# A change to a kernel

A Trainium2 kernel in raw Bass. Each change is traced through the code before it is run; then its result is given, and at the end why.

## The inputs

The reference program's inputs, by name, type and shape:

~~~text
L0_attn_x: float32 [8, 256, 256]
L0_attn_time_decay: float32 [256]
L0_attn_time_first: float32 [256]
L0_attn_time_mix_k: float32 [256]
L0_attn_time_mix_v: float32 [256]
L0_attn_time_mix_r: float32 [256]
L0_attn_Wk: float32 [256, 256]
L0_attn_Wv: float32 [256, 256]
L0_attn_Wr: float32 [256, 256]
L0_attn_Wo: float32 [256, 256]
L0_ffn_gate_w: float32 [8, 256]
L0_ffn_gate_proj: float32 [8, 176, 256]
L0_ffn_up_proj: float32 [8, 176, 256]
L0_ffn_down_proj: float32 [8, 256, 176]
L1_attn_q_w: float32 [256, 256]
L1_attn_q_b: float32 [256]
L1_attn_k_w: float32 [256, 256]
L1_attn_k_b: float32 [256]
L1_attn_v_w: float32 [256, 256]
L1_attn_v_b: float32 [256]
L1_attn_o_w: float32 [256, 256]
L1_attn_o_b: float32 [256]
L1_ffn_w1: float32 [704, 256]
L1_ffn_w2: float32 [704, 256]
L1_ffn_w3: float32 [256, 704]
~~~

## The kernel

This version passes the check below. Parts that the changes do not touch are left out, as marked.

~~~python
from contextlib import ExitStack
import concourse.bass as bass
from concourse import mybir
P = 128
F32 = mybir.dt.float32
F32R = mybir.dt.float32r
U32 = mybir.dt.uint32
ALU = mybir.AluOpType
ACT = mybir.ActivationFunctionType
AX_X = mybir.AxisListType.X
B, T, C = 8, 256, 256
KC = C // P
NT = T // P
E, F = 8, 176
FE = P // E
NCH = F // FE
HID = 704
NF = -(-HID // P)
HEAD = 16
NH = C // HEAD
HK = NH // KC
KVW = P + HK
VW = C + HK
LN_EPS = 1e-5
Z_EPS = 1e-6
GAMMA_EPS = 1e-8
LOW = -1e38
MIX, U_COL, TD_COL, QB_COL = 0, 3, 4, 5
NVEC = 6
HDEPTH = 4
SDEPTH = 3
def rotating(c, depth, per_batch=NCH):
    if c >= depth:
        return depth
    back = [x for x in range(per_batch) if x % depth == c % depth][-1]
    return per_batch - back + c
def past(eng, sem, value):
    if isinstance(value, int) and value < 1:
        return
    eng.wait_ge(sem, value)
def build(nc, xT, x, vecs, rows, consts, mask, Wk, Wv, Wr, Wo, gate_w, w_gate, w_up, w_down,
          Wq3, Wk3, Wv3, Wo3, W1, W2, W3, out):
    ctx = ExitStack()
    with ctx:
        def sb(name, shape, dt=F32):
            return ctx.enter_context(nc.sbuf_tensor(name, shape, dt))
        def pb(name, shape):
            return ctx.enter_context(nc.psum_tensor(name, shape, F32))
        def sem(name):
            return ctx.enter_context(nc.semaphore(name))
# ... lines 51 to 78 left out
        vS = sb("vS", [P, KC, T])
        ra = sb("ra", [P, KC, T])
        rn = sb("rn", [P, KC, T])
        M = sb("M", [P, KC, 1 + T])
        AR = sb("AR", [P, 4, KC, T])
        V2 = sb("V2", [P, 2, KC, T])
        ND = sb("ND", [P, 2, KC, 1 + T])
# ... lines 86 to 95 left out
        TW = sb("TW", [P, T])
# ... lines 97 to 104 left out
        STAGE = KC * NCH * P
        arena = sb("arena", [P, 2 * STAGE])
# ... lines 107 to 110 left out
        U = KC * T
# ... lines 112 to 114 left out
        kt = arena[:, 3 * U:4 * U].rearrange("p (t c) -> p t c", t=NT)
        ke = arena[:, 4 * U:5 * U].rearrange("p (t c) -> p t c", t=NT)
        an = arena[:, 5 * U:6 * U].rearrange("p (t c) -> p t c", t=NT)
        x4 = arena[:, 6 * U:7 * U].rearrange("p (t c) -> p t c", t=NT)
        VX, KV, FB = 7 * U, 7 * U + NT * VW, 7 * U + NT * VW + KC * KVW
        vx = arena[:, VX:KV].rearrange("p (t c) -> p t c", t=NT)
        kvm = arena[:, KV:FB].rearrange("p (k c) -> p k c", k=KC)
        fb = arena[:, FB:FB + SDEPTH * T].rearrange("p (s t) -> p s t", s=SDEPTH)
        assert FB + SDEPTH * T <= 2 * STAGE
        zr = sb("zr", [P, NT, NH])
        xh = sb("xh", [P, KC, T], F32R)
        xl = sb("xl", [P, KC, T], F32R)
# ... lines 127 to 134 left out
        G = pb("G", [P, 2, 2, T])
        D = pb("D", [P, NT, C])
        Tb = pb("Tb", [P, KC, T])
        Q = pb("Q", [P, 3, 2 * T])
        O = pb("O", [P, NT, C])
# ... lines 140 to 142 left out
        in_gate, in_up, in_down, in_w12, in_w3 = map(sem, ("in_gate", "in_up", "in_down", "in_w12", "in_w3"))
        in_att, out_x4, att_hi_ok, att_lo_ok = map(sem, ("in_att", "out_x4", "att_hi_ok", "att_lo_ok"))
        preset, decay_e, wdec_ok, pads_ok = map(sem, ("preset", "decay_e", "wdec_ok", "pads_ok"))
        gate_hi_ok, gate_lo_ok = sem("gate_hi_ok"), sem("gate_lo_ok")
        up_hi_ok, up_lo_ok = sem("up_hi_ok"), sem("up_lo_ok")
        down_hi_ok, down_lo_ok = sem("down_hi_ok"), sem("down_lo_ok")
        wsum_ok, gamma_ok, thr_ok, w12a_ok, w12q_ok, w3a_ok, w3q_ok = map(
            sem, ("wsum_ok", "gamma_ok", "thr_ok", "w12a_ok", "w12q_ok", "w3a_ok", "w3q_ok"))
        dx_ok, mixk_ok, mix_ok, kp1_ok, kvr_ok, kS_ok, vS_ok, ra_ok, M_ok = map(
            sem, ("dx_ok", "mixk_ok", "mix_ok", "kp1_ok", "kvr_ok", "kS_ok", "vS_ok", "ra_ok", "M_ok"))
        lag_ok, ar_ok, exps_ok, ea_ok, v2_ok, nd_ok, t1_ok = map(
            sem, ("lag_ok", "ar_ok", "exps_ok", "ea_ok", "v2_ok", "nd_ok", "t1_ok"))
        nd2_ok, qq_ok, ln_ok, arg_ok, sr_ok, y_ok, o1_ok = map(
            sem, ("nd2_ok", "qq_ok", "ln_ok", "arg_ok", "sr_ok", "y_ok", "o1_ok"))
# ... lines 157 to 168 left out
        x2Tp_ok, x2h_ok, x2l_ok, x2b_ok, q_ok, k_ok, v_ok = map(
            sem, ("x2Tp_ok", "x2h_ok", "x2l_ok", "x2b_ok", "q_ok", "k_ok", "v_ok"))
        qt_ok, qe_ok, qp_ok, kt_ok, kc_ok, ke_ok, kp_ok, vx_ok = map(
            sem, ("qt_ok", "qe_ok", "qp_ok", "kt_ok", "kc_ok", "ke_ok", "kp_ok", "vx_ok"))
        kvp_ok, kvm_ok, at_ok, ze_ok, zr_ok, an_ok, anTp_ok, anh_ok, anl_ok, o3_ok = map(
            sem, ("kvp_ok", "kvm_ok", "at_ok", "ze_ok", "zr_ok", "an_ok", "anTp_ok", "anh_ok", "anl_ok", "o3_ok"))
        x3Tp_ok, x3h_ok, x3l_ok, f12_ok, th_ok, fx_ok, fh_ok, fl_ok, w3_ok = map(
            sem, ("x3Tp_ok", "x3h_ok", "x3l_ok", "f12_ok", "th_ok", "fx_ok", "fh_ok", "fl_ok", "w3_ok"))
        xT_v = xT.rearrange("(k p) (n t) -> n p k t", p=P, t=T)
        x_v = x.rearrange("n (t p) c -> n p t c", p=P)
        out_v = out.rearrange("n (t p) c -> n p t c", p=P)
        def batch_of(view, n):
            return view[bass.ds(n, 1)].rearrange("n p a b -> (n p) a b") if not isinstance(n, int) else view[n]
        def flat(w):
            return w[:, :, :].rearrange("p a b -> p (a b)")
        def chunked(w):
            return w.rearrange("(k p) d -> p k d", p=P)
        LOOP = (2, B - 2)
        def slots(eng, slot):
            for b in range(-2, LOOP[0]):
                slot(b, 0 <= b, 1 <= b, -1 <= b, True)
            with eng.Fori(*LOOP) as b:
                slot(b, True, True, True, True)
            for b in range(LOOP[1], B + 1):
                slot(b, b < B, True, b + 1 < B, b + 2 < B)
        def value_products(eng):
            for i, e in ((0, 1), (1, 3)):
                last = eng.tensor_tensor(V2[:, i, :, :], AR[:, e, :, :], vS[:, :, :], ALU.mult)
            last.then_inc(v2_ok, 1)
        block = ctx.enter_context(nc.Block())
        @block.sync
        def _(sp):
# ... lines 201 to 205 left out
            sp.dma_start(stage[0], w_gate).then_inc(in_gate, 16)
            def slot(b, experts, attn, rwkv, proj):
                if isinstance(b, int) and b == -2:
                    sp.wait_ge(mix_ok, 1)
# ... lines 210 to 212 left out
                    return
                if proj and not (isinstance(b, int) and b == -1):
                    sp.wait_ge(mix_ok, b + 2)
                    sp.dma_start(xs[:, :, 1:], batch_of(xT_v, b + 2)).then_inc(in_xT, 16)
                if rwkv:
                    if experts:
                        sp.wait_ge(x1k_ok, b + 1)
                        sp.wait_ge(x1Tp_ok, b + 1)
                    sp.dma_start(x1[:, :, :], batch_of(x_v, b + 1)).then_inc(in_x, 16)
                if isinstance(b, int) and b == -1:
# ... lines 223 to 227 left out
                    for i in range(3):
                        sp.dma_start(bias[:, i, :], rows[i:i + 1, :].broadcast_to([P, C])).then_inc(in_msk, 16)
                    sp.wait_ge(up_hi_ok, 1)
                    sp.wait_ge(up_lo_ok, 1)
# ... lines 232 to 243 left out
                if attn:
                    sp.wait_ge(x_ok[3], b)
                    sp.dma_start(batch_of(out_v, b - 1), x4[:, :, :]).then_inc(out_x4, 16)
            slots(sp, slot)
            sp.wait_ge(out_x4, 16 * B)
        @block.tensor
        def _(pe):
            def f32_product(dst, pairs):
                for i, (l, r) in enumerate(pairs):
                    last = pe.matmul(dst, l, r, start=i == 0, stop=i == len(pairs) - 1)
                return last
            def transposes(src, dst):
                for t in range(NT):
                    for k in range(KC):
                        last = pe.transpose(dst[:, k, t * P:(t + 1) * P], src[:, t, k * P:(k + 1) * P], ident)
                return last
            def split_product(dst, pairs):
                return f32_product(dst, [p for (lh, ll), (rh, rl) in pairs for p in ((lh, rh), (lh, rl), (ll, rh))])
            def gate_up(b, c):
                if c == 0:
                    pe.wait_ge(x1h_ok, b + 1)
                    pe.wait_ge(x1l_ok, b + 1)
                past(pe, hu_ok, NCH * b + c - 1)
                cols = slice(c * P, (c + 1) * P)
                for i, (wh, wl) in enumerate(((gate_hi, gate_lo), (up_hi, up_lo))):
                    last = f32_product(G[:, c % 2, i, :], [
                        (w[:, k, cols], xx[:, k, :]) for k in range(KC)
                        for w, xx in ((wh, x1h), (wh, x1l), (wl, x1h))])
                last.then_inc(gu_ok, 1)
# ... lines 273 to 286 left out
            def router(b):
                pe.wait_ge(x1T_ok, b + 1)
                for t in range(NT):
                    last = f32_product(O[:, 0, t * E:(t + 1) * E],
                                       [(x1T[:, k, t * P:(t + 1) * P], gw[:, k, :]) for k in range(KC)])
                last.then_inc(router_ok, 1)
            def by_token(dst, j, t):
                tok = slice(t * P, (t + 1) * P)
                return split_product(dst, [((xh[:, k, tok], xl[:, k, tok]), (att_hi[:, j, k, :], att_lo[:, j, k, :]))
                                           for k in range(KC)])
            def project(b, j):
                if isinstance(b, int) and b == -2:
                    pe.wait_ge(in_kvr[j], 16)
                for d in range(KC):
                    last = f32_product(Q[:, j, d * T:(d + 1) * T],
                                       [(wkvr[:, j, k, d * P:(d + 1) * P], mix[:, j, k, :]) for k in range(KC)])
                return last
            def ternary(b, f):
                if f == 0:
                    pe.wait_ge(x3h_ok, b)
                    pe.wait_ge(x3l_ok, b)
                    if isinstance(b, int) and b == 1:
                        pe.wait_ge(w12q_ok, 1)
                if f < 3:
                    if not isinstance(b, int) or b + 2 < B:
                        pe.wait_ge(kS_ok, b + 3)
                        pe.wait_ge(vS_ok, b + 3)
                        pe.wait_ge(ra_ok, b + 3)
                else:
                    pe.wait_ge(fx_ok, NF * (b - 1) + f - 2)
# ... lines 317 to 321 left out
            def ternary_out(b, f):
                pe.wait_ge(fl_ok, NF * (b - 1) + f + 1)
                if f == 0 and (not isinstance(b, int) or b + 1 < B):
                    pe.wait_ge(r_ok[0], b + 2)
                if f == 0 and isinstance(b, int) and b == 1:
# ... lines 327 to 333 left out
                last.then_inc(w3_ok, 1)
            def slot(b, experts, attn, rwkv, proj):
                first = isinstance(b, int) and b == 0
                if experts:
# ... lines 338 to 376 left out
                if attn:
# ... lines 378 to 383 left out
                    for d in range(KC):
                        last = f32_product(O[:, d, 0:KVW], [(ke[:, t, d * P:(d + 1) * P], vx[:, t, d * P:d * P + KVW])
                                                            for t in range(NT)])
                    last.then_inc(kvp_ok, 1)
# ... lines 388 to 390 left out
                if attn:
                    pe.wait_ge(kvm_ok, b)
                    pe.wait_ge(qp_ok, b)
                    for t in range(NT):
                        for d in range(KC):
                            last = pe.matmul(Q[:, 1 + t, d * KVW:(d + 1) * KVW], qS[:, d, t * P:(t + 1) * P],
                                             kvm[:, d, :], start=True, stop=True)
                    last.then_inc(at_ok, 1)
                if proj:
                    pe.wait_ge(mixk_ok, b + 3)
                    if not attn:
                        past(pe, kS_ok, b + 2)
                    project(b, 0).then_inc(kp1_ok, 1)
                if experts:
                    down(b, 1)
                if attn:
                    pe.wait_ge(an_ok, b)
                    if experts:
                        pe.wait_ge(tw_ok, b + 1)
                    transposes(an, Tb).then_inc(anTp_ok, 1)
                if experts:
                    gate_up(b, 5)
                    down(b, 2)
                if proj:
                    pe.wait_ge(mix_ok, b + 3)
                    if not attn:
                        past(pe, vS_ok, b + 2)
                        past(pe, ra_ok, b + 2)
                    project(b, 1)
                    project(b, 2).then_inc(kvr_ok, 1)
# ... lines 421 to 433 left out
                if experts:
                    gate_up(b, 7)
                    down(b, 4)
                if rwkv:
                    pe.wait_ge(y_ok, b + 2)
                    if isinstance(b, int) and b == -1:
# ... lines 440 to 465 left out
                if experts:
                    down(b, 7)
                if rwkv:
                    pe.wait_ge(x_ok[0], b + 2)
                    if attn:
                        pe.wait_ge(x3l_ok, b)
                    elif experts:
                        pe.wait_ge(tw_ok, b + 1)
# ... lines 474 to 494 left out
            pe.wait_ge(preset, 3)
            slots(pe, slot)
        @block.scalar
        def _(act):
            def copy(dst, src):
                return act.activation(dst, src, ACT.Copy)
            def silu(b, c):
                act.wait_ge(gu_ok, NCH * b + c + 1)
                past(act, hl_ok, NCH * b + c + 1 - rotating(c, HDEPTH))
                act.activation(hb[:, c % HDEPTH, :], G[:, c % 2, 0, :], ACT.Silu).then_inc(silu_ok, 1)
            def h_high(b, c):
                act.wait_ge(h_ok, NCH * b + c + 1)
                past(act, down_ok, NCH * b + c + 1 - rotating(c, SDEPTH))
                copy(hh[:, c % SDEPTH, :], hb[:, c % HDEPTH, :]).then_inc(hh_ok, 1)
            def values_and_gate(b):
                act.wait_ge(kvr_ok, b + 3)
                past(act, v2_ok, b + 2)
                copy(vS[:, :, :], Q[:, 1, :].rearrange("p (k t) -> p k t", k=KC)).then_inc(vS_ok, 1)
                r = Q[:, 2, :].rearrange("p (k t) -> p k t", k=KC)
                act.activation(ra[:, :, :], r, ACT.Abs)
                act.activation(rn[:, :, :], r, ACT.Relu, scale=-1.0).then_inc(ra_ok, 1)
            def tanh_half(b, f):
                act.wait_ge(f12_ok, NF * (b - 1) + f + 1)
                past(act, fl_ok, NF * (b - 1) + f + 1 - SDEPTH)
                act.activation(fb[:, f % SDEPTH, :], Q[:, f % 3, 0:T], ACT.Tanh, scale=0.5).then_inc(th_ok, 1)
            def f_high(b, f):
                act.wait_ge(fx_ok, NF * (b - 1) + f + 1)
                past(act, w3_ok, NF * (b - 1) + f + 1 - SDEPTH)
                copy(fh[:, f % SDEPTH, :], fb[:, f % SDEPTH, :]).then_inc(fh_ok, 1)
            def slot(b, experts, attn, rwkv, proj):
                first = isinstance(b, int) and b == 0
                if experts:
                    act.wait_ge(x_ok[0], b + 1)
                    past(act, r_ok[1], b)
                    copy(x1k[:, :, :], x1[:, :, :]).then_inc(x1k_ok, 1)
                    silu(b, 0)
                    silu(b, 1)
                if attn:
                    act.wait_ge(x2Tp_ok, b)
                    copy(xh[:, :, :], Tb[:, :, :]).then_inc(x2h_ok, 1)
                if experts:
                    act.wait_ge(gap_ok, b + 1)
                    act.activation(gap[:, :], gap[:, :], ACT.Tanh, scale=0.5).then_inc(tanh_ok, 1)
                    silu(b, 2)
                if rwkv:
                    act.wait_ge(ar_ok, b + 2)
                    act.activation(AR[:, :, :, :], AR[:, :, :, :], ACT.Exp).then_inc(exps_ok, 1)
                    if isinstance(b, int) and b == -1:
                        values_and_gate(b - 1)
                    act.wait_ge(ra_ok, b + 2)
                    act.activation(ra[:, :, :], ra[:, :, :], ACT.Exp, scale=-1.0).then_inc(ea_ok, 1)
                if isinstance(b, int) and b == -1:
                    act.wait_ge(in_up, 16)
                    copy(flat(up_hi), stage[1]).then_inc(up_hi_ok, 1)
                if experts:
                    act.wait_ge(twp_ok, b + 1)
                    copy(TW[:, :], Tb[:, 0, :]).then_inc(tw_ok, 1)
                if attn:
                    act.wait_ge(kc_ok, b)
                    act.activation(ke, ke, ACT.Exp).then_inc(ke_ok, 1)
                    act.wait_ge(qt_ok, b)
                    act.activation(qS, qS, ACT.Exp).then_inc(qe_ok, 1)
                if experts:
                    h_high(b, 0)
                    if first:
                        act.wait_ge(in_att, 64)
                        copy(att_hi[:, :, :, :], raw_att).then_inc(att_hi_ok, 1)
                    silu(b, 3)
                    h_high(b, 1)
                    silu(b, 4)
                    h_high(b, 2)
                    h_high(b, 3)
                    silu(b, 5)
                    h_high(b, 4)
                if rwkv:
                    act.preload_act_table_set("natural_log_exp_and_others")
                    act.wait_ge(qq_ok, b + 2)
                    act.activation(AR[:, 2, :, :], AR[:, 2, :, :], ACT.Ln).then_inc(ln_ok, 1)
                if attn:
                    act.wait_ge(anTp_ok, b)
                    copy(xh[:, :, :], Tb[:, :, :]).then_inc(anh_ok, 1)
                if rwkv:
                    act.wait_ge(arg_ok, b + 2)
                    act.activation(AR[:, 3, :, :], AR[:, 3, :, :], ACT.Exp, scale=-1.0).then_inc(sr_ok, 1)
                if experts:
                    silu(b, 6)
                    h_high(b, 5)
                if proj:
                    act.wait_ge(kp1_ok, b + 3)
                    if rwkv:
                        act.wait_ge(t1_ok, b + 2)
                    copy(kS, Q[:, 0, :].rearrange("p (k t) -> p k t", k=KC)).then_inc(kS_ok, 1)
                    if not (isinstance(b, int) and b == -2):
                        values_and_gate(b)
                if isinstance(b, int) and b == -2:
# ... lines 590 to 599 left out
                if attn:
                    act.wait_ge(x3Tp_ok, b)
                    copy(xh[:, :, :], Tb[:, :, :]).then_inc(x3h_ok, 1)
                if experts:
                    silu(b, 9)
# ... lines 605 to 612 left out
                if attn:
                    f_high(b, 1)
                    tanh_half(b, 2)
                if rwkv:
                    act.wait_ge(x1Tp_ok, b + 2)
                    copy(x1T[:, :, :], Tb[:, :, :]).then_inc(x1T_ok, 1)
# ... lines 619 to 629 left out
            act.wait_ge(in_vec, 16)
            act.activation(wdec[:, :], vec[:, :, TD_COL], ACT.Exp).then_inc(decay_e, 1)
            slots(act, slot)
        @block.vector
        def _(dve):
            def add_residual(i, psum, res, dst, value):
                dve.tensor_tensor(dst, psum, res, ALU.add).then_inc(r_ok[i], 1)
                dve.wait_ge(r_ok[i], value)
                for t in range(NT):
                    last = dve.bn_stats(st[:, i, t, :], dst[:, t, :])
                last.then_inc(st_ok[i], 1)
                dve.wait_ge(preset, 4)
                dve.wait_ge(st_ok[i], value)
                for t in range(NT):
                    last = dve.bn_aggr(mv[:, i, t, :], st[:, i, t, :])
                last.then_inc(mv_ok[i], 1)
            def normalise(i, src, dst, value):
                dve.wait_ge(rs_ok[i], value)
                dve.wait_ge(mv_ok[i], value)
                for t in range(NT):
                    last = dve.tensor_scalar(dst[:, t, :], src[:, t, :], mv[:, i, t, 0:1], rs[:, i, t:t + 1],
                                             ALU.subtract, ALU.mult)
                last.then_inc(x_ok[i], 1)
            def low_transposed(hi_ok, lo_ok, value):
                dve.wait_ge(hi_ok, value)
                dve.tensor_tensor(xl[:, :, :], Tb[:, :, :], xh[:, :, :].bitcast(F32), ALU.subtract).then_inc(lo_ok, 1)
            def maxima(b):
                dve.wait_ge(kS_ok, b + 3)
                for k in range(KC):
                    last = dve.tensor_tensor_scan(M[:, k, 1:], wdec[:, k:k + 1].broadcast_to([P, T]), kS[:, k, :],
                                                  LOW, ALU.add, ALU.max)
                last.then_inc(M_ok, 1)
            def exponents(b, part):
                if part == 0:
                    dve.wait_ge(M_ok, b + 3)
                if part < KC:
                    k = part
                    dve.scalar_tensor_tensor(AR[:, 2, k, :], kS[:, k, :], vec[:, k, U_COL:U_COL + 1],
                                             M[:, k, 0:T], ALU.add, ALU.subtract)
                    last = dve.scalar_tensor_tensor(AR[:, 0, k, :], M[:, k, 0:T], wdec[:, k:k + 1],
                                                    M[:, k, 1:], ALU.add, ALU.subtract)
                    if part == KC - 1:
                        last.then_inc(lag_ok, 1)
                        dve.tensor_tensor(AR[:, 1, :, :], kS[:, :, :], M[:, :, 1:], ALU.subtract)
                else:
                    dve.wait_ge(lag_ok, b + 3)
                    dve.tensor_scalar(AR[:, 3, :, :], AR[:, 2, :, :], 0.0, None, ALU.min)
                    dve.tensor_scalar(AR[:, 2, :, :], AR[:, 2, :, :], 0.0, -1.0, ALU.max, ALU.mult)\
                       .then_inc(ar_ok, 1)
            def mixed(j):
                for k in range(KC):
                    last = dve.scalar_tensor_tensor(mix[:, j, k, :], dx[:, k, :], vec[:, k, MIX + j:MIX + j + 1],
                                                    xs[:, k, 0:T], ALU.mult, ALU.add)
                return last
            def gate_times_up(b, c):
                dve.wait_ge(silu_ok, NCH * b + c + 1)
                h = hb[:, c % HDEPTH, :]
                dve.tensor_tensor(h, h, G[:, c % 2, 1, :], ALU.mult).then_inc(hu_ok, 1)
            def ternary_gate(b, f):
                dve.wait_ge(th_ok, NF * (b - 1) + f + 1)
                h = fb[:, f % SDEPTH, :]
                dve.scalar_tensor_tensor(h, h, 1.0, Q[:, f % 3, T:2 * T], ALU.add, ALU.mult).then_inc(fx_ok, 1)
            def low_part(raw, hi, lo):
                return dve.tensor_tensor(lo, raw, hi.bitcast(F32), ALU.subtract)
            def quantise_sums():
                dve.wait_ge(down_lo_ok, 1)
                dve.memset(stage[0][HID % P:, (NF - 1) * C:NF * C], 0.0).then_inc(pads_ok, 1)
                dve.wait_ge(in_w12, 32)
                for j in range(2):
                    dve.tensor_reduce(wsum[:, j:j + 1], raw12[:, j, :, :], mybir.AxisListType.XY, ALU.add,
                                      apply_absolute_value=True).then_inc(wsum_ok, 1)
                dve.wait_ge(in_w3, 32)
                dve.wait_ge(pads_ok, 1)
                dve.tensor_reduce(wsum[:, 2:3], raw3, mybir.AxisListType.XY, ALU.add,
                                  apply_absolute_value=True).then_inc(wsum_ok, 1)
            def quantise_thresholds():
                dve.wait_ge(gamma_ok, 1)
                for i, s in enumerate((0.5, -0.5)):
                    last = dve.tensor_scalar(thr[:, i, :], O[:, 0, 0:3], s / (C * HID), s * GAMMA_EPS, ALU.mult,
                                             ALU.add)
                last.then_inc(thr_ok, 1)
                dve.wait_ge(thr_ok, 1)
            def quantise(j):
                tmp = mix[:, :, :, :].rearrange("p a b c -> p (a b c)")[:, 0:KC * HID].rearrange(
                    "p (k n) -> p k n", k=KC)
                w = (w1q, w2q)[j]
                dve.tensor_scalar(tmp, raw12[:, j, :, :], thr[:, 1, j:j + 1], None, ALU.is_lt).then_inc(w12a_ok, 1)
                dve.wait_ge(w12a_ok, j + 1)
                last = dve.scalar_tensor_tensor(w[:, :, 0:HID], raw12[:, j, :, :], thr[:, 0, j:j + 1], tmp,
                                                ALU.is_gt, ALU.subtract)
                if j:
                    last.then_inc(w12q_ok, 1)
                    dve.wait_ge(w12q_ok, 1)
            def quantise_out():
                a = mix[:, :, :, :].rearrange("p a b c -> p (a b c)")[:, 0:NF * C].rearrange("p (k c) -> p k c", k=NF)
                r3 = stage[0][:, 0:NF * C].rearrange("p (k c) -> p k c", k=NF)
                dve.tensor_scalar(a, r3, thr[:, 1, 2:3], 0.5, ALU.is_lt, ALU.mult).then_inc(w3a_ok, 1)
                dve.tensor_scalar(r3, r3, thr[:, 0, 2:3], 0.5, ALU.is_gt, ALU.mult).then_inc(w3a_ok, 1)
                dve.wait_ge(w3a_ok, 2)
                dve.tensor_tensor(w3q[:, :, :], r3, a, ALU.subtract).then_inc(w3q_ok, 1)
                dve.wait_ge(w3q_ok, 1)
            def slot(b, experts, attn, rwkv, proj):
                first = isinstance(b, int) and b == 0
                if experts:
                    gate_times_up(b, 0)
                    gate_times_up(b, 1)
                if attn:
                    low_transposed(x2h_ok, x2l_ok, b)
                if experts:
                    dve.wait_ge(router_ok, b + 1)
                    dve.tensor_copy(lg[:, :, :], O[:, 0, 0:NT * E].rearrange("p (t e) -> p t e", t=NT))\
                       .then_inc(lg_ok, 1)
                    dve.wait_ge(preset, 4)
                    dve.wait_ge(lg_ok, b + 1)
                    for t in range(NT):
                        last = dve.max(mx8[:, t, :], lg[:, t, :])
                    last.then_inc(mx_ok, 1)
                    dve.wait_ge(mx_ok, b + 1)
                    past(dve, top_ok, b)
                    dve.tensor_tensor(gap[:, :], mx8[:, :, 1], mx8[:, :, 0], ALU.subtract).then_inc(gap_ok, 1)
                    for t in range(NT):
                        last = dve.max_index(ix8[:, t, :], mx8[:, t, :], lg[:, t, :])
                    last.then_inc(ix_ok, 1)
                    dve.wait_ge(ix_ok, b + 1)
                    dve.tensor_copy(sel[:, :, :], ix8[:, :, 0:2]).then_inc(sel_ok, 1)
                    if first:
                        dve.wait_ge(in_cst, 16)
                    dve.wait_ge(tanh_ok, b + 1)
                    for i, s in enumerate((-0.5, 0.5)):
                        last = dve.tensor_scalar(top[:, i, :], gap[:, :], s, 0.5, ALU.mult, ALU.add)
                    last.then_inc(top_ok, 1)
                    dve.wait_ge(top_ok, b + 1)
                    dve.wait_ge(sel_ok, b + 1)
                    past(dve, twp_ok, b)
                    for t in range(NT):
                        dve.tensor_scalar(twt[:, t, :], expert_of, sel[:, t, 0:1], top[:, 0, t:t + 1],
                                          ALU.is_equal, ALU.mult)
                        last = dve.tensor_scalar(twb[:, t, :], expert_of, sel[:, t, 1:2], top[:, 1, t:t + 1],
                                                 ALU.is_equal, ALU.mult)
                    last.then_inc(twab_ok, 1)
                    dve.wait_ge(twab_ok, b + 1)
                    dve.tensor_tensor(twt[:, :, :], twt[:, :, :], twb[:, :, :], ALU.add).then_inc(twt_ok, 1)
                    gate_times_up(b, 2)
                if attn:
                    if isinstance(b, int) and b == 1:
                        dve.wait_ge(in_msk, 64)
                    dve.wait_ge(k_ok, b)
                    dve.tensor_tensor(kt, Q[:, 1, :].rearrange("p (t c) -> p t c", t=NT),
                                      bias[:, 0:1, :].broadcast_to([P, NT, C]), ALU.add).then_inc(kt_ok, 1)
                    dve.wait_ge(kt_ok, b)
                    dve.tensor_scalar(ke, kt, 0.0, None, ALU.min).then_inc(kc_ok, 1)
                    dve.wait_ge(v_ok, b)
                    v = Q[:, 2, :].rearrange("p (t c) -> p t c", t=NT)
                    for k in range(KC):
                        last = dve.tensor_tensor(vx[:, :, k * KVW:k * KVW + P], v[:, :, k * P:(k + 1) * P],
                                                 bias[:, 1:2, k * P:(k + 1) * P].broadcast_to([P, NT, P]), ALU.add)
                    last.then_inc(vx_ok, 1)
                    dve.wait_ge(ke_ok, b)
                    dve.scalar_tensor_tensor(ke, kt, 1.0, ke, ALU.add, ALU.max).then_inc(kp_ok, 1)
                    dve.wait_ge(q_ok, b)
                    for k in range(KC):
                        last = dve.tensor_scalar(qS[:, k, :], Q[:, 0, k * T:(k + 1) * T], vec[:, k, QB_COL:QB_COL + 1],
                                                 0.0, ALU.add, ALU.min)
                    last.then_inc(qt_ok, 1)
                if proj:
                    dve.wait_ge(dx_ok, b + 3)
                    if not (isinstance(b, int) and b == -2):
                        dve.wait_ge(kvr_ok, b + 2)
                    mixed(0).then_inc(mixk_ok, 1)
                if attn:
                    dve.wait_ge(qe_ok, b)
                    for k in range(KC):
                        last = dve.scalar_tensor_tensor(qS[:, k, :], Q[:, 0, k * T:(k + 1) * T], qb1[:, k:k + 1],
                                                        qS[:, k, :], ALU.add, ALU.max)
                    last.then_inc(qp_ok, 1)
                if first:
                    dve.wait_ge(att_hi_ok, 1)
                    low_part(raw_att, att_hi[:, :, :, :], att_lo[:, :, :, :]).then_inc(att_lo_ok, 1)
                if experts:
                    gate_times_up(b, 3)
                if attn:
                    dve.wait_ge(kvp_ok, b)
                    dve.tensor_tensor(kvm, O[:, :, 0:KVW], msk[:, :, :], ALU.mult).then_inc(kvm_ok, 1)
                if proj:
                    mixed(1)
                    mixed(2).then_inc(mix_ok, 1)
                if rwkv:
                    dve.wait_ge(exps_ok, b + 2)
                    for k in range(KC):
                        dve.tensor_tensor_scan(ND[:, 1, k, 1:], AR[:, 0, k, :], AR[:, 1, k, :], 0.0, ALU.mult,
                                               ALU.add)
                    if isinstance(b, int) and b == -1:
                        dve.wait_ge(vS_ok, 1)
                        value_products(dve)
                    dve.wait_ge(v2_ok, b + 2)
                    for k in range(KC):
                        last = dve.tensor_tensor_scan(ND[:, 0, k, 1:], AR[:, 0, k, :], V2[:, 0, k, :], 0.0,
                                                      ALU.mult, ALU.add)
                    last.then_inc(nd_ok, 1)
                if experts:
                    gate_times_up(b, 4)
                if attn:
                    dve.wait_ge(at_ok, b)
                    dve.tensor_scalar(zr[:, :, :], Q[:, 1:3, P:P + NH], Z_EPS, None, ALU.add).then_inc(ze_ok, 1)
                    dve.wait_ge(ze_ok, b)
                    dve.reciprocal(zr[:, :, :], zr[:, :, :]).then_inc(zr_ok, 1)
                    dve.wait_ge(zr_ok, b)
                    for t in range(NT):
                        src = Q[:, 1 + t, 0:KC * (P + NH)].rearrange("p (k c) -> p k c", k=KC)[:, :, 0:P].rearrange(
                            "p k (h e) -> p k h e", e=HEAD)
                        last = dve.tensor_tensor(
                            an[:, t, :].rearrange("p (k h e) -> p k h e", k=KC, e=HEAD), src,
                            zr[:, t, :].rearrange("p (k h) -> p k h", k=KC).unsqueeze(3).broadcast_to(
                                [P, KC, HK, HEAD]), ALU.mult)
                    last.then_inc(an_ok, 1)
                if rwkv:
                    dve.wait_ge(nd_ok, b + 2)
                    for i in range(2):
                        last = dve.tensor_tensor(AR[:, i, :, :], ND[:, i, :, 0:T], AR[:, 2, :, :], ALU.mult)
                    last.then_inc(t1_ok, 1)
                    dve.wait_ge(t1_ok, b + 2)
                    dve.tensor_tensor(V2[:, 0, :, :], AR[:, 0, :, :], V2[:, 1, :, :], ALU.add)
                    dve.tensor_tensor(AR[:, 1, :, :], AR[:, 1, :, :], AR[:, 3, :, :], ALU.add).then_inc(nd2_ok, 1)
                    dve.wait_ge(nd2_ok, b + 2)
                    dve.wait_ge(ea_ok, b + 2)
                    dve.scalar_tensor_tensor(AR[:, 2, :, :], ra[:, :, :], 1.0, AR[:, 1, :, :], ALU.add,
                                             ALU.mult).then_inc(qq_ok, 1)
                if experts:
                    gate_times_up(b, 5)
                if attn:
                    low_transposed(anh_ok, anl_ok, b)
                if rwkv:
                    dve.wait_ge(ln_ok, b + 2)
                    dve.tensor_tensor(AR[:, 3, :, :], rn[:, :, :], AR[:, 2, :, :], ALU.add).then_inc(arg_ok, 1)
                if first:
                    quantise_sums()
                if experts:
                    gate_times_up(b, 6)
                if rwkv:
                    dve.wait_ge(sr_ok, b + 2)
                    dve.tensor_tensor(y, V2[:, 0, :, :], AR[:, 3, :, :], ALU.mult).then_inc(y_ok, 1)
                if attn:
                    dve.wait_ge(o3_ok, b)
                    dve.wait_ge(x2b_ok, b)
                    add_residual(2, O[:, :, :], x2, x3, b)
                if first:
                    quantise_thresholds()
                    quantise(0)
                if experts:
                    gate_times_up(b, 7)
                if attn:
                    normalise(2, x3, x3, b)
                if rwkv:
                    dve.wait_ge(o1_ok, b + 2)
                    dve.wait_ge(in_x, 16 * (b + 2))
                    add_residual(0, O[:, :, :], x1[:, :, :], x1[:, :, :], b + 2)
                if experts:
                    gate_times_up(b, 8)
                if proj and not attn:
                    maxima(b)
                if rwkv:
                    normalise(0, x1, x1, b + 2)
                if first:
                    quantise(1)
                    quantise_out()
                if experts:
                    gate_times_up(b, 9)
                if attn:
                    low_transposed(x3h_ok, x3l_ok, b)
                    if proj:
                        maxima(b)
                    ternary_gate(b, 0)
                if proj:
                    exponents(b, 0)
                if attn:
                    ternary_gate(b, 1)
                if experts:
                    gate_times_up(b, 10)
                if proj:
                    exponents(b, 1)
                if attn:
                    ternary_gate(b, 2)
                if rwkv:
                    dve.wait_ge(x1T_ok, b + 2)
                    if experts:
                        dve.wait_ge(gu_ok, NCH * (b + 1))
                    dve.tensor_copy(x1h[:, :, :], x1T[:, :, :]).then_inc(x1h_ok, 1)
                    dve.wait_ge(x1h_ok, b + 2)
                    dve.tensor_tensor(x1l[:, :, :], x1T[:, :, :], x1h[:, :, :].bitcast(F32), ALU.subtract)\
                       .then_inc(x1l_ok, 1)
                if attn:
                    ternary_gate(b, 3)
                if proj:
                    exponents(b, 2)
                if attn:
                    ternary_gate(b, 4)
                    ternary_gate(b, 5)
                if experts:
                    dve.wait_ge(down_ok, NCH * (b + 1))
                    dve.wait_ge(x1k_ok, b + 1)
                    if attn:
                        dve.wait_ge(r_ok[2], b)
                    add_residual(1, D[:, :, :], x1k[:, :, :], x2, b + 1)
                if attn:
                    dve.wait_ge(w3_ok, NF * b)
                    past(dve, out_x4, 16 * (b - 1))
                    add_residual(3, O[:, :, :], x3, x4[:, :, :], b)
                if experts:
                    if first:
                        dve.memset(vx[:, :, P:KVW], 1.0)
                    normalise(1, x2, x2, b + 1)
                if attn:
                    normalise(3, x4, x4, b)
            dve.memset(xs[:, :, 0:1], 0.0).then_inc(preset, 1)
            dve.memset(M[:, :, 0:1], LOW)
            dve.memset(ND[:, :, :, 0:1], 0.0).then_inc(preset, 1)
            dve.memset(ones[:, :], 1.0).then_inc(preset, 1)
            dve.memset(w1q[:, :, HID:].bitcast(F32), 0.0)
            dve.memset(w2q[:, :, HID:].bitcast(F32), 0.0)
            dve.memset(eps[:, :], LN_EPS)
            dve.memset(neghalf[:, :], -0.5).then_inc(preset, 1)
            dve.wait_ge(preset, 4)
            dve.wait_ge(in_vec, 16)
            dve.tensor_scalar(qb1[:, :], vec[:, :, QB_COL], 1.0, None, ALU.add)
            dve.wait_ge(decay_e, 1)
            dve.tensor_scalar(wdec[:, :], wdec[:, :], -1.0, None, ALU.mult).then_inc(wdec_ok, 1)
            dve.wait_ge(wdec_ok, 1)
            slots(dve, slot)
        @block.gpsimd
        def _(pool):
            def deviation(i, value):
                pool.wait_ge(mv_ok[i], value)
                pool.tensor_tensor(ve[:, i, :], mv[:, i, :, 1], eps[:, :], ALU.add).then_inc(ve_ok[i], 1)
                pool.wait_ge(ve_ok[i], value)
                pool.tensor_tensor(rs[:, i, :], ve[:, i, :], neghalf[:, :], ALU.pow).then_inc(rs_ok[i], 1)
            def low_part(hi_ok, raw, hi, lo, lo_ok):
                pool.wait_ge(hi_ok, 1)
                pool.tensor_tensor(flat(lo), raw, flat(hi).bitcast(F32), ALU.subtract).then_inc(lo_ok, 1)
            def difference(b):
                pool.wait_ge(in_xT, 16 * (b + 3))
                past(pool, mix_ok, b + 2)
                pool.tensor_tensor(dx[:, :, :], xs[:, :, 1:], xs[:, :, 0:T], ALU.subtract).then_inc(dx_ok, 1)
            def weigh(b, c):
                pool.wait_ge(hu_ok, NCH * b + c + 1)
                if c == 0:
                    pool.wait_ge(tw_ok, b + 1)
                h = hb[:, c % HDEPTH, :]
                pool.tensor_tensor(h, h, TW[:, :], ALU.mult).then_inc(h_ok, 1)
            def h_low(b, c):
                pool.wait_ge(hh_ok, NCH * b + c + 1)
                pool.tensor_tensor(hl[:, c % SDEPTH, :], hb[:, c % HDEPTH, :], hh[:, c % SDEPTH, :].bitcast(F32),
                                   ALU.subtract).then_inc(hl_ok, 1)
            def f_low(b, f):
                pool.wait_ge(fh_ok, NF * (b - 1) + f + 1)
                pool.tensor_tensor(fl[:, f % SDEPTH, :], fb[:, f % SDEPTH, :], fh[:, f % SDEPTH, :].bitcast(F32),
                                   ALU.subtract).then_inc(fl_ok, 1)
            def slot(b, experts, attn, rwkv, proj):
                if isinstance(b, int) and b == -1:
                    difference(b)
                if attn:
                    pool.wait_ge(x2Tp_ok, b)
                    pool.tensor_tensor(x2, x2, bias[:, 2:3, :].broadcast_to([P, NT, C]), ALU.add)\
                        .then_inc(x2b_ok, 1)
                if proj and not (isinstance(b, int) and b == -1):
                    difference(b)
                if rwkv and not (isinstance(b, int) and b == -1):
                    pool.wait_ge(exps_ok, b + 2)
                    pool.wait_ge(vS_ok, b + 2)
# ... lines 998 to 1017 left out
                if experts:
                    h_low(b, 5)
                    weigh(b, 7)
                if rwkv:
                    deviation(0, b + 2)
                if isinstance(b, int) and b == -1:
# ... lines 1024 to 1052 left out
def kernel(**inputs):
# ... lines 1054 to 1058 left out
    def turned(w):
        return np.ascontiguousarray(w.T)
    def by_channel(w):
        t = w.reshape(E, NCH, FE, KC, P).transpose(4, 3, 1, 0, 2)
        return np.ascontiguousarray(t).reshape(P, KC * NCH * P)
# ... lines 1064 to 1067 left out
    consts[:, 1, :] = np.repeat(np.arange(E, dtype=f32), FE)
    heads = np.arange(P) // HEAD
    share = (heads[:, None] == heads[None, :]).astype(f32)
    own = (heads[:, None] == np.arange(HK)[None, :]).astype(f32)
    mask = np.stack([np.concatenate([share, own], 1), np.concatenate([own, share], 1)], 1)
    arrays = {
# ... lines 1074 to 1091 left out
    args = [nc.dram_tensor(f"in_{k}", v.shape, mybir.dt.from_np(v.dtype), kind="ExternalInput").ap()
            for k, v in arrays.items()]
    out = nc.dram_tensor("out_0", (B, T, C), F32, kind="ExternalOutput").ap()
# ... lines 1095 to 1098 left out
~~~

## The check

Each version is built for the chip and then run in the instruction-level simulator with its race detector on. The run must end, and the outputs must be finite and agree with the reference within bounds. A version can fail by a data race, a semaphore race, a deadlock, NaN or inf, wrong values, a read of memory that it has not written, or a refusal by the build. The simulator fills memory that was never written with NaN and refuses most reads of bytes that still belong to an earlier tile.

## Change 1, to the kernel above

~~~diff
--- before.py
+++ after.py
@@ -513,6 +513,9 @@
                 r = Q[:, 2, :].rearrange("p (k t) -> p k t", k=KC)
                 act.activation(ra[:, :, :], r, ACT.Abs)
                 act.activation(rn[:, :, :], r, ACT.Relu, scale=-1.0).then_inc(ra_ok, 1)
+            def gate_exponential(b):
+                act.wait_ge(ra_ok, b + 2)
+                act.activation(ra[:, :, :], ra[:, :, :], ACT.Exp, scale=-1.0).then_inc(ea_ok, 1)
             def tanh_half(b, f):
                 act.wait_ge(f12_ok, NF * (b - 1) + f + 1)
                 past(act, fl_ok, NF * (b - 1) + f + 1 - SDEPTH)
@@ -541,17 +544,18 @@
                     act.activation(AR[:, :, :, :], AR[:, :, :, :], ACT.Exp).then_inc(exps_ok, 1)
                     if isinstance(b, int) and b == -1:
                         values_and_gate(b - 1)
-                    act.wait_ge(ra_ok, b + 2)
-                    act.activation(ra[:, :, :], ra[:, :, :], ACT.Exp, scale=-1.0).then_inc(ea_ok, 1)
-                if isinstance(b, int) and b == -1:
+                    gate_exponential(b)
                     act.wait_ge(in_up, 16)
                     copy(flat(up_hi), stage[1]).then_inc(up_hi_ok, 1)
+                if attn:
+                    act.wait_ge(kc_ok, b)
+                    act.activation(ke, ke, ACT.Exp).then_inc(ke_ok, 1)
                 if experts:
                     act.wait_ge(twp_ok, b + 1)
                     copy(TW[:, :], Tb[:, 0, :]).then_inc(tw_ok, 1)
-                if attn:
-                    act.wait_ge(kc_ok, b)
-                    act.activation(ke, ke, ACT.Exp).then_inc(ke_ok, 1)
+                if rwkv and not (isinstance(b, int) and b == -1):
+                    gate_exponential(b)
+                if attn:
                     act.wait_ge(qt_ok, b)
                     act.activation(qS, qS, ACT.Exp).then_inc(qe_ok, 1)
                 if experts:
@@ -659,6 +663,20 @@
                     last = dve.tensor_tensor_scan(M[:, k, 1:], wdec[:, k:k + 1].broadcast_to([P, T]), kS[:, k, :],
                                                   LOW, ALU.add, ALU.max)
                 last.then_inc(M_ok, 1)
+            def divided(b):
+                dve.wait_ge(at_ok, b)
+                dve.tensor_scalar(zr[:, :, :], Q[:, 1:3, P:P + NH], Z_EPS, None, ALU.add).then_inc(ze_ok, 1)
+                dve.wait_ge(ze_ok, b)
+                dve.reciprocal(zr[:, :, :], zr[:, :, :]).then_inc(zr_ok, 1)
+                dve.wait_ge(zr_ok, b)
+                for t in range(NT):
+                    src = Q[:, 1 + t, 0:KC * (P + NH)].rearrange("p (k c) -> p k c", k=KC)[:, :, 0:P].rearrange(
+                        "p k (h e) -> p k h e", e=HEAD)
+                    last = dve.tensor_tensor(
+                        an[:, t, :].rearrange("p (k h e) -> p k h e", k=KC, e=HEAD), src,
+                        zr[:, t, :].rearrange("p (k h) -> p k h", k=KC).unsqueeze(3).broadcast_to(
+                            [P, KC, HK, HEAD]), ALU.mult)
+                last.then_inc(an_ok, 1)
             def exponents(b, part):
                 if part == 0:
                     dve.wait_ge(M_ok, b + 3)
@@ -732,6 +750,9 @@
                 first = isinstance(b, int) and b == 0
                 if experts:
                     gate_times_up(b, 0)
+                if attn and not (isinstance(b, int) and b == 1):
+                    normalise(3, x4, x4, b - 1)
+                if experts:
                     gate_times_up(b, 1)
                 if attn:
                     low_transposed(x2h_ok, x2l_ok, b)
@@ -805,14 +826,17 @@
                 if first:
                     dve.wait_ge(att_hi_ok, 1)
                     low_part(raw_att, att_hi[:, :, :, :], att_lo[:, :, :, :]).then_inc(att_lo_ok, 1)
-                if experts:
-                    gate_times_up(b, 3)
                 if attn:
                     dve.wait_ge(kvp_ok, b)
                     dve.tensor_tensor(kvm, O[:, :, 0:KVW], msk[:, :, :], ALU.mult).then_inc(kvm_ok, 1)
                 if proj:
                     mixed(1)
+                if experts:
+                    gate_times_up(b, 3)
+                if proj:
                     mixed(2).then_inc(mix_ok, 1)
+                if attn:
+                    divided(b)
                 if rwkv:
                     dve.wait_ge(exps_ok, b + 2)
                     for k in range(KC):
@@ -828,20 +852,6 @@
                     last.then_inc(nd_ok, 1)
                 if experts:
                     gate_times_up(b, 4)
-                if attn:
-                    dve.wait_ge(at_ok, b)
-                    dve.tensor_scalar(zr[:, :, :], Q[:, 1:3, P:P + NH], Z_EPS, None, ALU.add).then_inc(ze_ok, 1)
-                    dve.wait_ge(ze_ok, b)
-                    dve.reciprocal(zr[:, :, :], zr[:, :, :]).then_inc(zr_ok, 1)
-                    dve.wait_ge(zr_ok, b)
-                    for t in range(NT):
-                        src = Q[:, 1 + t, 0:KC * (P + NH)].rearrange("p (k c) -> p k c", k=KC)[:, :, 0:P].rearrange(
-                            "p k (h e) -> p k h e", e=HEAD)
-                        last = dve.tensor_tensor(
-                            an[:, t, :].rearrange("p (k h e) -> p k h e", k=KC, e=HEAD), src,
-                            zr[:, t, :].rearrange("p (k h) -> p k h", k=KC).unsqueeze(3).broadcast_to(
-                                [P, KC, HK, HEAD]), ALU.mult)
-                    last.then_inc(an_ok, 1)
                 if rwkv:
                     dve.wait_ge(nd_ok, b + 2)
                     for i in range(2):
@@ -892,10 +902,11 @@
                 if first:
                     quantise(1)
                     quantise_out()
+                if attn:
+                    low_transposed(x3h_ok, x3l_ok, b)
                 if experts:
                     gate_times_up(b, 9)
                 if attn:
-                    low_transposed(x3h_ok, x3l_ok, b)
                     if proj:
                         maxima(b)
                     ternary_gate(b, 0)
@@ -938,7 +949,7 @@
                     if first:
                         dve.memset(vx[:, :, P:KVW], 1.0)
                     normalise(1, x2, x2, b + 1)
-                if attn:
+                if attn and not experts:
                     normalise(3, x4, x4, b)
             dve.memset(xs[:, :, 0:1], 0.0).then_inc(preset, 1)
             dve.memset(M[:, :, 0:1], LOW)
~~~

### Trace

1. The hunks in diff order.
 - ACT: new helper `gate_exponential`, which waits `ra_ok`, rewrites `ra` in place and increments `ea_ok`.
 - ACT slot: the inline `ra` exponential and the second `if isinstance(b, int) and b == -1:` go. A call, the `ke` Exp and a later call are placed around the `up_hi` and `TW` copies.
 - DVE: new helper `divided` (`zr`, `an`, Q banks 1 and 2, `at_ok`, `ze_ok`, `zr_ok`, `an_ok`).
 - DVE slot start: `normalise(3, x4, x4, b - 1)` between products 0 and 1.
 - DVE: `gate_times_up(b, 3)` moves after `mixed(1)`, and `divided(b)` runs before the scans.
 - DVE: the old inline division is removed.
 - DVE: the low part of x3 (`xl`, `Tb`) moves before product 9.
 - DVE slot end: `normalise(3, ..., b)` only without experts.

2. ACT slot, indentation. In the kernel `if rwkv:` stands at 16 columns. Its body, with `if isinstance(b, int) and b == -1:`, stands at 20, and `values_and_gate(b - 1)` at 24. The new `gate_exponential(b)` stands at 20. The unchanged lines `act.wait_ge(in_up, 16)` and `copy(flat(up_hi), stage[1]).then_inc(up_hi_ok, 1)` also stand at 20. The 16-column `if` that guarded them is deleted. All three now belong to `if rwkv:` and run in every slot with `rwkv`, that is b = -1 to 6.

3. First trip, b = -1. `values_and_gate(-2)` raises `ra_ok` to 1. `gate_exponential(-1)` waits for 1 and raises `ea_ok` to 1. `in_up` is 16, `up_hi` is written once and `up_hi_ok` becomes 1. The later call is skipped by `not (isinstance(b, int) and b == -1)`. Near the slot's end `values_and_gate(-1)` raises `ra_ok` to 2. This trip equals the old one.

4. Trip b = 0: does `ra` get one exponential or two? The first call waits `ra_ok` for 2, already met, writes exp(-|r|) and raises `ea_ok` to 2. After the `TW` copy, `if rwkv and not (...)` is true, and the second call again waits `ra_ok` for 2. That count says nothing about the first exponential. The second reads `ra` and writes it over, with `ea_ok` then 3.

5. Does anything order the two? Between them stand `in_up`, `twp_ok` and, from b = 1, `kc_ok`. The first is met since slot -1. The others come from PE and DVE work, and no printed line makes either depend on `ea_ok` being 2 at that point. The Trainium skill, on the Vector engine, warns that a same-engine read after write needs a semaphore and says the same of a ScalarE accumulator output used by the next op; the Bass rules call same-engine waits often required. The order by semaphore is therefore absent.

6. The DVE reader. `dve.wait_ge(ea_ok, b + 2)` at b = 0 asks for 2, which the first call supplies. The DVE then reads `ra` in `scalar_tensor_tensor(AR[:, 2, :, :], ra[:, :, :], 1.0, ...)`. The second call writes `ra` with no wait on that read, and the read has no wait on the second write. From b = 1 the count is ahead: `ea_ok` is already 3, the wanted value, so the wait passes before either exponential of that slot. An unordered read and write of `ra` follows. Where the second write wins, the values are exp(-exp(-|r|)) as well.

7. The repeated `up_hi` copy at b = 0. `in_up` stays at 16, so the wait passes. ACT writes all of `up_hi` after `silu(0, 2)`, which had `gu_ok` at 3. PE `gate_up(0, 3)` waits only `past(pe, hu_ok, 2)`, given by DVE products 0 and 1, and reads `up_hi[:, k, cols]` as a weight. No printed wait puts that matmul before or after the copy. PE reads and ACT writes the same SBUF bytes.

8. What does `stage[1]` hold then? SP waits `up_hi_ok` and `up_lo_ok` for 1 and goes on to lines left out, so the load into it is not shown. In slot 1 and later the arena's second half (columns 2816 to 5632, with STAGE = 2·11·128) holds most of `an`, all of `x4` (3072 to 3584), `vx`, `kvm` and `fb`. If `stage[1]` is that half, the copy fills `up_hi` with activations. Its definition is left out, so only the write side of step 7 is relied on.

9. Deferred normalisation. Slots 2 to 7 normalise b - 1 after product 0. Slot 8 has no experts, so it normalises 7 near its start and 8 at its end. `x_ok[3]` reaches 8. SP slot b waits for `x_ok[3]` b, met at the start of DVE slot b + 1. `gate_times_up(b + 1, 0)` needs `x1h` of slot b and no SP transfer behind that wait. `add_residual(3)` of slot b waits `out_x4` for 16·(b - 1), from the DMA that waits x_ok[3] = b - 1. No cycle.

10. `divided(b)` earlier: `at_ok` needs `kvm_ok` and `qp_ok`, both from earlier DVE lines, plus PE steps partly left out. Product 3 now precedes it, after `kvm`, and `silu(b, 3)` needs `h_high` 0 to 1, hence `weigh` on Pool, which waits `tw_ok`. `kvm` is issued before product 3, so `at_ok` does not hang on it in the printed lines. Whether hidden PE lines put a later product first cannot be said.

11. `low_transposed(x3h_ok, ...)` before product 9: ACT issues the `xh` copy of x3 before `silu(b, 9)`, so the new DVE order matches ACT's. It closes. `ke` before `TW`: `ke` waits on `kc_ok`, whose DVE chain follows product 2, already fed by `silu(b, 2)`; `tw_ok` is not among those waits in the printed lines.

12. Weighing. The deleted guard makes ACT rewrite `ra` and `up_hi` in slot 0 and after. The in-place pair on `ra`, the DVE read of `ra` and the PE read of `up_hi` are unordered whatever the schedule, and arise in slot 0. Wrong values would follow, but only at the end, and no deadlock is met before. The forecast is that the race detector reports a data race first.

Verdict before the run: it fails with a data race (chance of passing: 3 in 100).

### Result

The version failed with a data race.

~~~text
RaceCondition: Single-core race (core 0)
READ(arena) without proper synchronization with prior op WRITE(arena) that updates in_att to 16, but this READ only waited on in_att >= 0. The prior op is SDMA packets on HWDGE queue of SP (qSPDynamicHW) engines 0,1,2,3,4,5,6,7,8,9,10,11,12,13,14,15 (#17 on engine 0).
Prior Instruction I-74 :  SP DMACopy wait:S[up_lo_ok]>=1 out=[dt.float32@arena_set+2816:[[5632, 128], [256, 2], [1, 256]]] in=[dt.float32@in_Wq3_set:[[256, 128], [32768, 2], [1, 256]]] queue=qSPDynamicHW mode=Copy oob_is_err=True cce_op=AluOpType.bypass single_packet=False ant_dge_precooked=True  update:S[in_att]+=16
Current Instruction I-2404 : ACT Activation wait:S[in_up]>=16 out=[dt.float32r@up_hi_set:[[2816, 128], [1, 2816]]] in=[dt.float32@arena_set+2816:[[5632, 128], [1, 2816]], 0, 1, 0] func=ActivationFunctionType.Copy  update:S[up_hi_ok]++1
~~~

## Trying a fix

Steps 2, 7 and 8 found it: `I-2404` repeats the `up_hi` copy from `arena` column 2816, `stage[1]`, where `I-74` loads `in_Wq3` for `in_att`; `in_up` at 16 does not cover that load. The three lines must run only at b = -1, which also removes step 4's second exponential.

~~~diff
--- before.py
+++ after.py
@@ -545,7 +545,7 @@
                     if isinstance(b, int) and b == -1:
                         values_and_gate(b - 1)
-                    gate_exponential(b)
-                    act.wait_ge(in_up, 16)
-                    copy(flat(up_hi), stage[1]).then_inc(up_hi_ok, 1)
+                        gate_exponential(b)
+                        act.wait_ge(in_up, 16)
+                        copy(flat(up_hi), stage[1]).then_inc(up_hi_ok, 1)
                 if attn:
                     act.wait_ge(kc_ok, b)
~~~

The copy runs once, and `ea_ok` rises once per slot, to b + 2, so both unordered accesses disappear. Moving the later exponential behind `TW` keeps its `ra_ok` wait. The remaining risk is a second fault in the deferred `x4` normalisation, the earlier `divided(b)` or the `ke` copy order, each resting partly on left-out PE and Pool lines; the printed waits close in all three, which weighs for a pass. Chance of passing: 88 in 100.

The patched version passed the check.

The run confirms that the indented lines cure the fault; the patched version was not run on a chip. Nothing of the change is given up and no order is added beyond the lost guard. "`ea_ok` rises once per slot" holds only for slots -1 to 6, and step 8 left `stage[1]` open rather than finding it. The call of `gate_exponential` and the copy were not tested apart.

## Why change 1 failed

The deciding rule comes from the Trainium skill's DMA page: data is known to have landed from the full semaphore increment of its own DMA. The semaphore of an earlier load, already met, orders nothing after a later one. Before the change the guard kept the copy to slot -1, and SP's `sp.wait_ge(up_hi_ok, 1)` kept the staging bytes from reuse until it had run. A chip would be harmed too, since the copies from slot 1 on, which follow ACT's wait for `in_att` 64, replace `up_hi` with other data in any order.

The trace in hindsight. The forecast was right. Step 2 decided it, reading the lost guard from the indentation. The reported pair is the one that step 8 left open; the trace relied on the `up_hi` and `ra` pairs instead, and no run reported those. The message settles step 8's doubt: `stage[1]` starts at `arena_set+2816`.

Step 8 is false in "most of `an`": `an` spans columns 2560 to 3072, so 256 of its 512 columns, half. Step 10 is false in "`silu(b, 3)` needs `h_high` 0 to 1": only `h_high(b, 0)` precedes it on ACT. Steps 6 and 12 are false in calling the DVE's read of `ra` unordered with the second exponential. In slots 0 to 6 ACT issues `silu(b, 3)` after both exponentials, and `gate_times_up(b, 3)` waits for its `silu_ok` before the DVE reads `ra`. That read would meet a wrong value, not a race; only the in-place pair on ACT lacks a wait. Step 12 is also false in laying the rewrite of `ra` to the deleted guard: that guard covered only the `up_hi` copy, and the second exponential comes from `gate_exponential(b)` standing at 20 columns, outside the inner `if`.

The pass of the patched version bears out steps 9 and 11, and answers step 10's open question about hidden PE lines: no deadlock arose there.

To carry over. When one-time setup code sits next to a moved per-slot step, check the indentation that remains: a lost guard repeats the setup copy in each slot, where its load semaphore is already met and its staging bytes are being refilled.
